# A change to a kernel

A Trainium2 kernel in raw Bass. Each change is traced through the code before it is run; then its result is given, and at the end why.

## The inputs

From the reference program:

~~~python
kernel_name = 'mk_gps_d1_gnn_r8_e88e23'
~~~

The reference program's inputs, by name, type and shape:

~~~text
x: float32 [6250, 256]
src: int32 [100000]
dst: int32 [100000]
L0_gnn_W1: float32 [256, 256]
L0_gnn_att_src1: float32 [4, 64]
L0_gnn_att_dst1: float32 [4, 64]
L0_gnn_b1: float32 [256]
L0_gnn_W2: float32 [256, 256]
L0_gnn_att_src2: float32 [4, 64]
L0_gnn_att_dst2: float32 [4, 64]
L0_gnn_b2: float32 [256]
L0_mix_Wqkv: float32 [1536, 256]
L0_mix_Wout: float32 [256, 512]
L0_mix_bout: float32 [256]
L0_ffn_gate_w: float32 [256, 16]
L0_ffn_gate_b: float32 [16]
L0_ffn_w1: float32 [16, 256, 512]
L0_ffn_b1: float32 [16, 512]
L0_ffn_w2: float32 [16, 512, 256]
L0_ffn_b2: float32 [16, 256]
L0_ffn_gamma: float32 [256]
L0_ffn_beta: float32 [256]
~~~

## The kernel

This version passes the check below. Parts that the changes do not touch are left out, as marked.

~~~python
from contextlib import ExitStack
import numpy as np
import concourse.bass as bass
from concourse import mybir
F32 = mybir.dt.float32
BF16 = mybir.dt.bfloat16
I32 = mybir.dt.int32
U32 = mybir.dt.uint32
ALU = mybir.AluOpType
ACT = mybir.ActivationFunctionType
AX = mybir.AxisListType
ds = bass.ds
P = 128
N = 6250
E = 100000
C = 256
H = 4
CH = C // H
NT = (N + P - 1) // P
# ... lines 20 to 26 left out
GW = C + H
# ... lines 28 to 36 left out
NX = 16
# ... lines 38 to 44 left out
class Chain:
    def __init__(self, eng, sem):
        self.eng, self.sem, self.base, self.n = eng, sem, 0, 0
# ... lines 48 to 51 left out
    def hold(self, ins, tick):
        self.n += 1
        ins.then_inc(self.sem, 1)
        hold(self.eng, self.sem, self.base + self.n, tick)
# ... lines 56 to 77 left out
BUFS = 4
# ... lines 79 to 81 left out
    skewed(eng, NT, BUFS, BUFS, 1, [(o, told(step)) for o, step in stages])
def uses(q, n=NT):
    return len(range(q, n, BUFS))
def later(i, n):
    return not isinstance(i, int) or i >= n
def build(nc, a, out):
# ... lines 88 to 94 left out
    xf_d = scratch("xf_d", ((NT + 1) * P, GW))
    moe_d = scratch("moe_d", ((NT + 1) * P, C))
    spare_d = scratch("spare_d", (2, P, P))
    weights_in = nc.alloc_semaphore(name="weights_in")
    with ExitStack() as top:
        def sb(name, shape, dt=F32, ctx=top):
            return ctx.enter_context(nc.sbuf_tensor(name, shape, dt))
        def stage(program, *args):
            own = []
            def sem(name):
                own.append(nc.alloc_semaphore(name=name))
                return own[-1]
            program(nc, *args, sem)
            nc.clear_and_free_semaphores(own)
            nc.all_engine_barrier()
        ident = sb("ident", [P, P])
        ones = sb("ones", [P, P])
        eps = sb("eps", [P, 1])
# ... lines 113 to 118 left out
        w1 = sb("w1", [P, NX, 2, FF])
        acc = sb("acc", [P, NT + 3, GW])
        extra = acc[:, NT, 0:4 * (NT + 1)].rearrange("p (t c) -> p t c", c=4)
        with ExitStack() as gnn:
            identb = sb("identb", [P, P], BF16, gnn)
            iota = sb("iota", [P, P], BF16, gnn)
            mixM = sb("mixM", [P, 2, C], F32, gnn)
# ... lines 126 to 147 left out
            stage(prepare_edges, a, srcp, ident, identb, ones, iota, eps, code, lower, upper, first_tile, passes)
            spare = w1[:, 14:16].rearrange("p e k f -> p (e k f)")
            ahead = w1[:, 12:16].rearrange("p e k f -> p (e k f)")
            hidden = (a, table[1], ident, dtab, wext1, spare)
            combine = (a, xnT_d, xf_d, moe_d, ident, ones, eps, mixM, hot, extra, w1, weights_in, ahead)
            stage(project_inputs, a, xnT_d, table[0], ident, eps, acc, dtab, dotsT, wkvT, wq, woutT, wext1)
            stage(bounds, 0, ident, ones, acc, dtab, own, peak, parts, wide)
            stage(maxima, 0, srcp, table[0], ident, identb, iota, own, peak, parts, wide, windows)
            stage(gat_edges, 0, srcp, table[0], *edges, attention, hidden)
            stage(bounds, 1, ident, ones, acc, dtab, own, peak, parts, wide)
            stage(maxima, 1, srcp, table[1], ident, identb, iota, own, peak, parts, wide, windows)
            stage(gat_edges, 1, srcp, table[1], *edges, None, combine)
        with ExitStack() as ffn:
            w2 = sb("w2", [P, NX, FF // P, C], F32, ffn)
# ... lines 162 to 168 stand in the diff
        def sb(name, shape, dt=F32):
            return ctx.enter_context(nc.sbuf_tensor(name, shape, dt))
        iota_i = sb("iota_i", [P, P], I32)
# ... lines 172 to 181 left out
        rows = sb("rows", [1, 2 * P])
# ... lines 183 to 192 left out
        ps = ctx.enter_context(nc.psum_tensor("pe_ps", [P, 512], F32))
        ps2 = ctx.enter_context(nc.psum_tensor("pe_ps2", [P, 512], F32))
        s = {n: sem("e_" + n) for n in ("filled", "loaded", "stored", "consts", "steps", "turned", "rowed", "spread", "tiled", "zeroed")}
        block = ctx.enter_context(nc.Block())
# ... lines 197 to 199 left out
        def _(sp):
            sp.dma_start(srcp[0:E].rearrange("(p f) -> p f", p=P // 4), a["src"].rearrange("(p f) -> p f", p=P // 4)).then_inc(s["stored"], 16)
            sp.wait_ge(s["filled"], 3)
            sp.dma_start(srcp[E:NC * CE].rearrange("(p t) -> p t", t=KT), zero_i[0:P - REST, :]).then_inc(s["stored"], 16)
            sp.dma_start(dst_i[:, 0:FULL * KT].rearrange("p (k t) -> p k t", t=KT), whole).then_inc(s["loaded"], 16)
            sp.dma_start(dst_i[0:REST, FULL * KT:NC * KT], part).then_inc(s["loaded"], 16)
            sp.dma_start(by_chunk_i[0:FULL, :], a["dst"][0:FULL * CE].rearrange("(k e) -> k e", e=CE)).then_inc(s["loaded"], 16)
            sp.dma_start(by_chunk_i[FULL:NC, 0:REST * KT], a["dst"][FULL * CE:E].rearrange("(k e) -> k e", k=1)).then_inc(s["loaded"], 16)
            sp.wait_ge(s["stored"], 32)
        @block.gpsimd
        def _(pool):
            pool.memset(ones[:], 1.0)
            pool.memset(eps[:], EPS)
            pool.memset(ident[:], 0.0).then_inc(s["zeroed"], 1)
            pool.iota(iota_i[:], pattern=[[1, P]], base=0, channel_multiplier=0)
            pool.iota(partition_i[:], pattern=[[0, 1]], base=0, channel_multiplier=1)
            pool.wait_ge(s["zeroed"], 1)
            pool.affine_select(out=ident[:], in_=ident[:], compare_op=ALU.not_equal, fill=1.0, base=0,
                               pattern=[[-1, P]], channel_multiplier=1).then_inc(s["consts"], 1)
        @block.vector
        def _(dve):
# ... lines 221 to 228 left out
            dve.wait_ge(s["loaded"], 64)
# ... lines 230 to 238 left out
            dve.wait_ge(s["turned"], 1)
# ... lines 240 to 271 left out
        def _(pe):
            pe.wait_ge(s["consts"], 1)
            pe.wait_ge(s["tiled"], 1)
            pe.transpose(ps[0:1, 0:P], ends[:, 0:1], ident[:])
            pe.transpose(ps[0:1, P:2 * P], ends[:, 1:2], ident[:]).then_inc(s["turned"], 1)
            pe.wait_ge(s["rowed"], 1)
            pe.matmul(ps2[:, 0:2 * NC], ones[0:1, :], spread_row[:].rearrange("o a k -> o (a k)"), start=True, stop=True).then_inc(s["spread"], 1)
def project_inputs(nc, a, xnT_d, table, ident, eps, acc, dtab, dotsT, wkvT, wq, woutT, wext1, sem):
    with ExitStack() as ctx:
        def sb(name, shape, dt=F32):
            return ctx.enter_context(nc.sbuf_tensor(name, shape, dt))
        def pb(name, shape):
            return ctx.enter_context(nc.psum_tensor(name, shape, F32))
# ... lines 285 to 293 left out
        mv = sb("mv", [P, 2, 2])
        rs = sb("rs", [P, 2, 2])
# ... lines 296 to 300 left out
        loaded, steps, turned, moved = sem("i_loaded"), sem("i_steps"), sem("i_turned"), sem("i_moved")
        first_block = ExitStack()
        block = first_block.enter_context(nc.Block())
        @block.sync
        def _(sp):
            sp.dma_start(wext[:, :, 0:C], a["L0_gnn_W1"].rearrange("(k p) n -> p k n", p=P)).then_inc(loaded, 16)
            sp.dma_start(att[:, 0, :], a["L0_gnn_att_src1"].rearrange("(o h) c -> o (h c)", o=1).to_broadcast([P, C])).then_inc(loaded, 16)
            sp.dma_start(att[:, 1, :], a["L0_gnn_att_dst1"].rearrange("(o h) c -> o (h c)", o=1).to_broadcast([P, C])).then_inc(loaded, 16)
            sp.dma_start(wext1[:, :, 0:C], a["L0_gnn_W2"].rearrange("(k p) n -> p k n", p=P)).then_inc(loaded, 16)
            sp.dma_start(att1[:, 0, :], a["L0_gnn_att_src2"].rearrange("(o h) c -> o (h c)", o=1).to_broadcast([P, C])).then_inc(loaded, 16)
            sp.dma_start(att1[:, 1, :], a["L0_gnn_att_dst2"].rearrange("(o h) c -> o (h c)", o=1).to_broadcast([P, C])).then_inc(loaded, 16)
            sp.dma_start(wkv[:], a["L0_mix_Wqkv"][MI:3 * MI, :].rearrange("(k p) c -> p k c", p=P)).then_inc(loaded, 16)
            sp.dma_start(wq, a["L0_mix_Wqkv"][0:MI, :].rearrange("(k p) c -> p k c", p=P)).then_inc(loaded, 16)
            sp.dma_start(wout[:], a["L0_mix_Wout"].rearrange("(k p) c -> p k c", p=P)).then_inc(loaded, 16)
# ... lines 315 to 338 left out
        def _(pe):
            pe.wait_ge(loaded, 144)
            for g in range(6):
                if g:
                    pe.wait_ge(moved, g)
                for j in range(4):
                    if g < 4:
                        kc, q = g // 2, g % 2
                        ins = pe.transpose(psW[:, j * P:(j + 1) * P], wkv[:, 4 * q + j, kc * P:(kc + 1) * P], ident[:])
                    else:
                        ins = pe.transpose(psW[:, j * P:(j + 1) * P], wout[:, g - 4, j * P:(j + 1) * P], ident[:])
                ins.then_inc(turned, 1)
# ... lines 351 to 355 left out
        def _(sp):
            def load(i, q):
                r = rows_of(i)
                if later(i, BUFS):
                    sp.wait_ge(s["xn"], i - BUFS + 1)
                sp.dma_start(x[0:r, q, :], a["x"][ds(i * P, r), :]).then_inc(s[f"x_in{q}"], 16)
            tiles(sp, (0, load))
        @block2.gpsimd
        def _(pool):
            def store_h(i, q):
                pool.wait_ge(s["h_out"], i * 2 + 2)
                pool.dma_start(table[ds(i * P, P), :], acc[:, ds(i, 1), :].rearrange("p o f -> p (o f)")).then_inc(s["h_stored"], 16)
            tiles(pool, (0, store_h))
            pool.wait_ge(s["h_stored"], 16 * NT)
        @block2.vector
        def _(dve):
            first, norm = Chain(dve, s["first"]), Chain(dve, s["norm"])
            def stats(i, q):
# ... lines 374 to 377 left out
            def normalise(i, q):
# ... lines 379 to 386 left out
        def _(act):
            def project(i, q):
# ... lines 389 to 391 left out
            def root(i, q):
                act.wait_ge(s["stats"], i + 1)
                act.activation(rs[:, q % 2, 0:1], mv[:, q % 2, 1:2], ACT.Sqrt, bias=eps[:, 0:1]).then_inc(s["root"], 1)
            def turned(i, q):
# ... lines 396 to 406 left out
        def _(pe):
            def project(i, q):
# ... lines 409 to 414 left out
            def turn(i, q):
# ... lines 416 to 433 left out
def bounds(nc, layer, ident, ones, acc, dtab, own, peak, parts, wide, sem):
    with ExitStack() as ctx:
        def sb(name, shape, dt=F32):
            return ctx.enter_context(nc.sbuf_tensor(f"{name}_{layer}", shape, dt))
# ... lines 438 to 445 left out
        ps = ctx.enter_context(nc.psum_tensor(f"bd_ps{layer}", [P, 512], F32))
        s = {n: sem(f"bd{layer}_{n}") for n in ("steps", "ends", "turned", "diagonal", "spread")}
        block = ctx.enter_context(nc.Block())
# ... lines 449 to 473 left out
        def _(pe):
            pe.wait_ge(s["ends"], 1)
            pe.transpose(ps[0:2 * H, 0:P], ends[:], ident[:]).then_inc(s["turned"], 1)
            pe.wait_ge(s["diagonal"], 1)
            pe.matmul(ps[:, 256:256 + 2 * H], ones[0:2 * H, :], diag[:], start=True, stop=True).then_inc(s["spread"], 1)
# ... lines 479 to 481 left out
def maxima(nc, layer, srcp, table, ident, identb, iota, own, peak, parts, wide, windows, sem):
    with ExitStack() as ctx:
        def sb(name, shape, dt=F32):
            return ctx.enter_context(nc.sbuf_tensor(f"{name}_{layer}", shape, dt))
        def pb(name, shape, dt=F32):
            return ctx.enter_context(nc.psum_tensor(f"{name}_{layer}", shape, dt))
# ... lines 488 to 509 left out
        block = ctx.enter_context(nc.Block())
        def passes_over(eng, begin, step, end=None):
            rounds = eng.value_load(passes[0:1, 0:1], min_val=1, max_val=NT + 1)
# ... lines 513 to 521 left out
        def _(sp):
            def step(g, c):
                sp.wait_ge(s["read"], g + 1)
                sp.dma_start(idx[:], srcp[ds(c * CE, CE)].rearrange("(p t) -> p t", t=KT)).then_inc(s["idx_in"], 16)
            with far(sp):
                passes_over(sp, lambda r: None, step)
        @block.gpsimd
        def _(pool):
            def step(g, c):
                hold(pool, s["idx_in"], g * 16 + 16, s["tick"])
                for k in range(KT):
                    pool.indirect_dma_start(out=G[:, k, :], out_offset=None, in_=table,
                                            in_offset=bass.IndirectOffsetOnAxis(ap=idx[:, k:k + 1], axis=0)).then_inc(s["g_in"], 16)
            with far(pool):
                passes_over(pool, lambda r: None, step)
# ... lines 537 to 585 left out
        def _(act):
            def step(g, c):
                act.wait_ge(s["turned"], g + 1)
                act.activation(hotT[:], psT[:], ACT.Copy).then_inc(s["hotT"], 1)
            with far(act):
                passes_over(act, lambda r: None, step)
# ... lines 592 to 610 left out
def gat_edges(nc, layer, srcp, table, identb, iota, acc, own, peak, parts, windows, attention, last, sem):
    with ExitStack() as ctx:
        def sb(name, shape, dt=F32):
            return ctx.enter_context(nc.sbuf_tensor(f"{name}_{layer}", shape, dt))
        def pb(name, shape, dt=F32):
            return ctx.enter_context(nc.psum_tensor(f"{name}_{layer}", shape, dt))
# ... lines 617 to 633 left out
        if attention:
            xnT_d, eps, wkvT, wq, woutT, zmix, sq, ks, vs, xnT, dotsT, mixM = attention
            a, table_out, ident, dtab, wext, scratch = last
# ... lines 637 to 644 left out
            bias = scratch[:, 2 * C:2 * C + 2]
        else:
            a, xnT_d, xf_d, moe_d, ident, ones, eps, mixM, pair_hot, extra, w1, weights_in, scratch = last
# ... lines 648 to 658 left out
            hidden, xf, xfT, beta, gate = part(C), part(C), part(C), part(C), part(2 * NX).rearrange("p (k e) -> p k e", k=2)
            bias = part(2 * C)
            gbias = part(NX)
            logits = part(NT * NX).rearrange("p (t e) -> p t e", e=NX)
            st, mv, rs = part(6), part(2), part(3)
# ... lines 664 to 679 left out
        s = {n: sem(f"g{layer}_{n}") for n in names}
        block = ctx.enter_context(nc.Block())
        assert NC == 2 * NT
        PER_STORE = 16 if attention else 32
        def chunks(eng, begin, end, *stages):
            rounds = eng.value_load(passes[0:1, 0:1], min_val=1, max_val=NT + 1)
# ... lines 686 to 698 left out
        def nothing(r):
            pass
        def new_pass(eng):
            return lambda r: hold(eng, s["pass"], r * 2 + 2, s["tick"])
        def new_dest(eng):
            return lambda r: hold(eng, s["dests"], r + 1, s["tick"])
        def both_new(eng):
            def begin(r):
                new_pass(eng)(r)
                new_dest(eng)(r)
            return begin
        def dest_of(eng, i):
            return eng.value_load(dest[0:1, ds(i, 1)], min_val=0, max_val=NT + 2)
        @block.sync
        def _(sp):
            def load(g, c, q, par, use):
                sp.wait_ge(s["logits"], g + 1)
                sp.dma_start(idx[:, q, :], srcp[ds(c * CE, CE)].rearrange("(p t) -> p t", t=KT)).then_inc(s[f"idx_in{q}"], 16)
            sp.sem_inc(s["stored"], PER_STORE)
            if attention:
                for kc in range(2):
                    sp.dma_start(bias[:, kc:kc + 1], a["L0_gnn_b1"][kc * P:(kc + 1) * P].rearrange("(p o) -> p o", o=1)).then_inc(s["constants"], 16)
                def load_x(t, i, b, use):
# ... lines 722 to 751 stand in the diff
            steps = Chain(pool, s["dest_steps"])
            def dests():
                pool.tensor_scalar(dest[:], iota[0:1, 0:NT], behind[:, 0:1], float(NT + 2), ALU.add, ALU.min).then_inc(s["dests"], 1)
            def gather(g, c, q, par, use):
                pool.wait_ge(s[f"idx_in{q}"], 16 * use + 16)
                hold(pool, s["added"], g + 1, s["tick"])
# ... lines 758 to 760 left out
            def next_dests(r):
                hold(pool, s["stored"], r * (PER_STORE * NT) + PER_STORE * (NT + 1), s["tick"])
                pool.tensor_scalar(behind[:], behind[:], -SPREAD, None, ALU.add).then_inc(s["dest_steps"], 1)
                hold(pool, s["dest_steps"], r + 2, s["tick"])
# ... lines 765 to 771 left out
        def _(dve):
            dve.sem_inc(s["logits"], SLOTS)
            dve.sem_inc(s["target_read"], 1)
            dve.sem_inc(s["acc"], 4)
            dve.tensor_copy(code_r[:], code[:]).then_inc(s["pass"], 1)
            dve.tensor_copy(window_tile[:], first_tile[:]).then_inc(s["pass"], 1)
            dve.tensor_tensor(own[:], own[:], peak[:], ALU.subtract).then_inc(s["own"], 1)
# ... lines 779 to 788 left out
            def one_hot(g, c, q, par, use):
                for k in range(KT):
                    dve.tensor_scalar(hot[:, q, k, :], iota[:], code_r[:, ds(c * KT + k, 1)], None, ALU.is_equal).then_inc(s["hot"], 1)
# ... lines 792 to 798 stand in the diff
                dve.wait_ge(s["target_read"], g + 2)
                dve.wait_ge(s[f"g_in{q}"], 16 * KT * use + 16 * KT)
# ... lines 801 to 806 stand in the diff
                dve.tensor_tensor(f, f, w, ALU.mult).then_inc(s["scaled"], 1)
            def gain(g, c, q, par, use):
                first = dve.value_load(window_tile[0:1, ds(c, 1)], min_val=0, max_val=NT)
                dve.wait_ge(s["added"], g + 1 + SLOTS)
                for half_of, mask in enumerate((lower, upper)):
                    dve.wait_ge(s["acc"], g * 2 + 4)
                    into = acc[:, ds(first + half_of, 1), :].rearrange("p o f -> p (o f)")
                    dve.scalar_tensor_tensor(into, psA[:, par, 0:GW], mask[:, ds(c, 1)], into, ALU.mult, ALU.add).then_inc(s["acc"], 1)
            def denominators(t, i, b, use):
# ... lines 816 to 818 left out
                hold(dve, s["acc"], t * 4 + (8 if isinstance(i, int) and i == NT - 1 else 10), s["tick"])
                d = dest_of(dve, i)
                dve.reciprocal(rden[:], acc[:, ds(d, 1), C:GW].rearrange("p o h -> p (o h)")).then_inc(s["rden"], 1)
            def next_pass(r):
# ... lines 823 to 829 left out
            if attention:
                def sums(t, i, b, use):
                    dve.wait_ge(s["squared"], t + 1)
                    dve.tensor_reduce(ss[:, 0, :], sq.rearrange("p a (g d) -> p (a g) d", d=MD), AX.X, ALU.add).then_inc(s["kvsum"], 1)
                def keys(t, i, b, use):
                    key.at(t * 2)
                    dve.wait_ge(s["kvroot"], t + 1)
                    key.link(dve.reciprocal(ss[:, 2, :], ss[:, 1, :]))
                    key.link(dve.tensor_tensor(rkv[:], ss[:, 2, 0:MH], ss[:, 2, MH:2 * MH], ALU.mult))
                    dve.wait_ge(s["dots"], t + SLOTS)
                    dve.tensor_tensor(ks.rearrange("p (g d) -> p g d", d=MD), psKV[:, 0, :].rearrange("p (g d) -> p g d", d=MD),
                                      rkv[:].rearrange("p (g d) -> p g d", d=1).to_broadcast([P, MH, MD]), ALU.mult).then_inc(s["ks"], 1)
# ... lines 842 to 848 stand in the diff
                        dve.tensor_scalar(dotsT[h * MD:(h + 1) * MD, hp, h * MD:(h + 1) * MD], psM[h * MD:(h + 1) * MD, hp * P + h * MD:hp * P + (h + 1) * MD],
                                          1.0 / N, None, ALU.mult).then_inc(s["end"], 1)
# ... lines 851 to 853 left out
                dve.tensor_copy(mixM[:].rearrange("p k f -> p (k f)"), psM[:, 0:2 * C])
            else:
                steps = Chain(dve, s["end"])
                def stats(t, i, b, use):
                    hold(dve, s["mixed"], t + 1 + SLOTS, s["tick"])
                    dve.bn_stats(st, psY[:, 0:C]).then_inc(s["halves"], 1)
                    hold(dve, s["halves"], t + 1, s["tick"])
                    dve.bn_aggr(mv, st).then_inc(s["moments"], 1)
                def with_beta(t, i, b, use):
                    d = dest_of(dve, i)
                    dve.wait_ge(s["yb"], t + 1)
                    dve.tensor_tensor(acc[:, ds(d, 1), 0:C].rearrange("p o f -> p (o f)"), psY[:, 0:C], beta, ALU.add).then_inc(s["yb"], 1)
                def scales(t, i, b, use):
                    dve.wait_ge(s["root"], t + 1)
                    dve.reciprocal(rs[:, 1:2], rs[:, 0:1]).then_inc(s["inverse"], 1)
                    dve.wait_ge(s["inverse"], t + 1)
# ... lines 870 to 879 stand in the diff
                for k in range(2):
                    l = masked if k else logits
# ... lines 882 to 889 left out
                dve.tensor_tensor(gap[:], top[:, :, 1], top[:, :, 0], ALU.subtract).then_inc(s["gap"], 1)
                dve.wait_ge(s["exp"], 1)
                steps.link(dve.tensor_scalar(one[:], gap[:], 1.0, None, ALU.add))
                steps.link(dve.reciprocal(one[:], one[:]))
# ... lines 894 to 899 left out
        def _(act):
# ... lines 901 to 904 left out
            def floats(g, c, q, par, use):
                act.wait_ge(s["hot"], g * KT + KT)
                act.wait_ge(s["added"], g + 1)
                act.activation(hotf[:, q, :, :], hot[:, q, :, :], ACT.Copy).then_inc(s["hotf"], 1)
            def turned(g, c, q, par, use):
                act.wait_ge(s["turned"], g + 1)
                act.activation(hotT[:, q, :, :], psT[:], ACT.Copy).then_inc(s["hotT"], 1)
            def exps(g, c, q, par, use):
# ... lines 913 to 915 left out
            def divide(t, i, b, use):
# ... lines 917 to 924 left out
            if attention:
                def squares(t, i, b, use):
# ... lines 927 to 930 left out
                    act.wait_ge(s["dots"], t + 1)
                    act.activation(vs[b], psKV[:, 1, :], ACT.Copy).then_inc(s["vs"], 1)
                def roots(t, i, b, use):
                    act.wait_ge(s["kvsum"], t + 2)
                    act.activation(ss[:, 1, :], ss[:, 0, :], ACT.Sqrt, bias=eps[:, 0:1], scale=1.0 / MD).then_inc(s["kvroot"], 1)
                def relu(t, i, b, use):
                    act.wait_ge(s["fin_turned"], t + 2)
                    act.wait_ge(s["projected"], t + 1)
                    for kc in range(2):
                        ins = act.activation(hidT[:, kc, :], psF[:, kc * P:(kc + 1) * P], ACT.Relu, bias=bias[:, kc:kc + 1])
                    ins.then_inc(s["relu"], 1)
                def copies(t, i, b, use):
                    d = dest_of(act, i)
                    act.wait_ge(s["projected"], t + 2)
                    act.wait_ge(s["stored"], t * 16 + 16)
# ... lines 946 to 955 stand in the diff
                def root(t, i, b, use):
                    act.wait_ge(s["moments"], t + 1)
                    act.activation(rs[:, 0:1], mv[:, 1:2], ACT.Sqrt, bias=eps[:, 0:1]).then_inc(s["root"], 1)
                def normalise(t, i, b, use):
                    act.wait_ge(s["scale"], t + 1)
                    act.wait_ge(s["fin_turned"], t + 1)
                    act.wait_ge(s["stored"], t * 32 + 32)
                    act.activation(xf, psY[:, 0:C], ACT.Identity, bias=rs[:, 2:3], scale=rs[:, 1:2]).then_inc(s["xf"], 1)
                def xf_turned(t, i, b, use):
                    act.wait_ge(s["fin_turned"], t + 2)
                    act.wait_ge(s["gated"], t + 1)
                    act.activation(xfT, psX[:, 0:2 * P], ACT.Copy).then_inc(s["xfT"], 1)
# ... lines 968 to 977 stand in the diff
        def _(pe):
            pe.sem_inc(s["added"], SLOTS)
            pe.sem_inc(s["fin_turned"], 1)
            def targets(g, c, q, par, use):
# ... lines 982 to 984 left out
                if attention and later(c, 1):
                    pe.wait_ge(s["scaled"], g)
                for k in range(KT):
                    ins = pe.matmul(psD[:, 2 * k:2 * k + 2, :, :].rearrange("p g c h -> p (g c h)"), hotT[:, q, k, :], dwin[:, q, :], start=True, stop=True)
                ins.then_inc(s["targets"], 1)
            def turn(g, c, q, par, use):
# ... lines 991 to 994 left out
                ins.then_inc(s["turned"], 1)
            def add(g, c, q, par, use):
                pe.wait_ge(s["hotf"], g + 1)
                pe.wait_ge(s["scaled"], g + 1)
# ... lines 999 to 1002 left out
            if attention:
                def values(t, i, b, use):
# ... lines 1005 to 1009 left out
                def keys(t, i, b, use):
# ... lines 1011 to 1014 left out
                def dots(t, i, b, use):
# ... lines 1016 to 1018 left out
                    for hp in range(4):
                        ins = pe.matmul(psM[:, hp * P:(hp + 1) * P], vs[b][0:r, hp * P:(hp + 1) * P], ks[0:r, hp * P:(hp + 1) * P],
                                        start=(not later(i, 1) and hp == 0), stop=(r == LAST), skip_group_check=True)
                    ins.then_inc(s["dots"], 1)
                def fin_turn(t, i, b, use):
                    pe.wait_ge(s["hidden"], t + 2)
                    pe.wait_ge(s["out"], t * 2 + 4)
                    for kc in range(2):
                        ins = pe.transpose(psF[:, kc * P:(kc + 1) * P], hidden[:, kc * P:(kc + 1) * P], ident[:])
                    ins.then_inc(s["fin_turned"], 1)
                def project(t, i, b, use):
                    pe.wait_ge(s["relu"], t + 1)
                    for kc in range(2):
                        ins = pe.matmul(psF[:, 0:HW], hidT[:, kc, :], wext[:, kc, :], start=(kc == 0), stop=(kc == 1))
                    ins.then_inc(s["projected"], 1)
                pe.sem_inc(s["dots"], SLOTS)
# ... lines 1035 to 1041 stand in the diff
                ins.then_inc(s["end"], 1)
                pe.wait_ge(s["end"], 10)
                for kc in range(2):
# ... lines 1045 to 1047 left out
            else:
                def mix(t, i, b, use):
                    pe.wait_ge(s[f"x_in{b}"], 32 * use + 32)
                    pe.wait_ge(s["hidden"], t + 2)
                    pe.wait_ge(s["xf"], t + 1)
                    for kc in range(2):
                        pe.matmul(psY[:, 0:C], xnT[b][:, kc * P:(kc + 1) * P], mixM[:, kc, :], start=(kc == 0), stop=False)
                    pe.matmul(psY[:, 0:C], ident[:], x[b], start=False, stop=False)
                    pe.matmul(psY[:, 0:C], ones[0:1, :], bias[0:1, 0:C], start=False, stop=False)
                    pe.matmul(psY[:, 0:C], ident[:], hidden, start=False, stop=True).then_inc(s["mixed"], 1)
                def fin_turn(t, i, b, use):
                    pe.wait_ge(s["xf"], t + 2)
                    pe.wait_ge(s["xfT"], t + 1)
                    for kc in range(2):
                        ins = pe.transpose(psX[:, kc * P:(kc + 1) * P], xf[:, kc * P:(kc + 1) * P], ident[:])
                    ins.then_inc(s["fin_turned"], 1)
                def gates(t, i, b, use):
                    pe.wait_ge(s["xfT"], t + 2)
                    pe.wait_ge(s["gate_logits"], t + 1)
                    for kc in range(2):
                        ins = pe.matmul(psG[:, 0:NX], xfT[:, kc * P:(kc + 1) * P], gate[:, kc, :], start=(kc == 0), stop=(kc == 1))
# ... lines 1069 to 1077 stand in the diff
            return ctx.enter_context(nc.sbuf_tensor(name, shape, dt))
        GROUP = 3
        groups = [range(g, min(g + GROUP, NT)) for g in range(0, NT, GROUP)]
        rest = w1e[:].rearrange("p a k f -> p (a k f)")[:, NT * 2 * NX:]
        b1, across, before, number = rest[0:NX * FF // P, 0:P], rest[:, P:2 * P], rest[:, 2 * P:3 * P], rest[:, 3 * P:3 * P + NT]
# ... lines 1083 to 1085 left out
        total, carry = (work[:, o:o + size].rearrange("p (e t) -> p e t", t=NT) for o in (size, 2 * size))
# ... lines 1087 to 1108 left out
        ps = [ctx.enter_context(nc.psum_tensor(f"ops{n}", [P, 512], F32)) for n in range(4)]
# ... lines 1110 to 1112 left out
        s = {n: sem("o_" + n) for n in ("consts", "steps", "both", "ranked", "pads", "slots", "places", "tokens", "listed", "b1", "b1T", "extra",
                                        "upto", "column", "past", "owner")}
        block = ctx.enter_context(nc.Block())
# ... lines 1116 to 1118 left out
        def _(sp):
            sp.dma_start(xf_d.rearrange("(t p) c -> p t c", p=P)[:, :, C:GW], extra).then_inc(s["extra"], 16)
            sp.wait_ge(s["extra"], 16)
        @block.scalar
        def _(act):
            act.dma_start(b1, a["L0_ffn_b1"].rearrange("e (k p) -> (e k) p", p=P)).then_inc(s["b1"], 16)
            act.dma_start(w1[:, NX - 4:NX, :, :], a["L0_ffn_w1"][NX - 4:NX].rearrange("e (k p) f -> p e k f", p=P)).then_inc(weights_in, 16)
            for e in range(0, NX, 4):
                act.dma_start(w2[:, e:e + 4, :, :], a["L0_ffn_w2"][e:e + 4].rearrange("e (k p) f -> p e k f", p=P)).then_inc(weights_in, 16)
            act.wait_ge(s["b1T"], 1)
            act.activation(b1T[:].rearrange("p e k -> p (e k)"), psB[:, 0:NX * FF // P], ACT.Copy)
            for g, group in enumerate(groups):
                act.wait_ge(s["places"], g + 1)
                for m, i in enumerate(group):
                    pair = places[:, g % 2, 2 * m:2 * m + 2, :]
                    act.activation(pair, pair, ACT.Copy, scale=number[:, i:i + 1]).then_inc(s["tokens"], 1)
        @block.gpsimd
        def _(pool):
            pool.memset(before, 1.0).then_inc(s["pads"], 1)
            pool.iota(across_i[:], pattern=[[1, P]], base=0, channel_multiplier=0).then_inc(s["consts"], 1)
            pool.iota(number_i[:], pattern=[[P, NT]], base=1, channel_multiplier=1).then_inc(s["consts"], 1)
            pool.wait_ge(s["pads"], 1)
            pool.affine_select(out=before, in_=before, compare_op=ALU.is_gt, fill=0.0, base=0,
                               pattern=[[1, P]], channel_multiplier=-1).then_inc(s["consts"], 1)
# ... lines 1143 to 1234 left out
def experts(nc, a, xf_d, moe_d, spare_d, ident, expert, expert_f, token, landed, w1, w1e, w2, b1T, acc, weights_in, sem):
    with ExitStack() as ctx:
        def sb(name, shape, dt=F32):
            return ctx.enter_context(nc.sbuf_tensor(name, shape, dt))
        def pb(name):
            return ctx.enter_context(nc.psum_tensor(name, [P, 2, 512], F32))
# ... lines 1241 to 1244 left out
        scaled = sb("xscaled", [P, 2, C])
# ... lines 1246 to 1251 left out
        block = ctx.enter_context(nc.Block())
# ... lines 1253 to 1259 left out
        def _(sp):
            def bias(j, q):
                e = expert_of(sp, j)
                if later(j, 2):
                    sp.wait_ge(s["o"], j - 1)
                sp.dma_start(b2[:, q % 2, :], a["L0_ffn_b2"][ds(e, 1), :].to_broadcast([P, C])).then_inc(s[f"b2_{q % 2}"], 16)
            pairs(sp, (0, bias))
        @block.scalar
        def _(act):
            def turned(j, q):
                act.wait_ge(s["turned"], j + 1)
                if later(j, 2):
                    act.wait_ge(s["hid_ps"], j - 1)
                act.activation(xT[:, q % 2, :, :].rearrange("p k f -> p (k f)"), psX[:, q % 2, 0:2 * P], ACT.Copy).then_inc(s["xT"], 1)
            def weights(j, q):
# ... lines 1275 to 1277 left out
                act.activation(w1e[:, q % 2, :, :].rearrange("p k f -> p (k f)"), w1[:, ds(e, 1), :, :].rearrange("p o k f -> p (o k f)"), ACT.Copy).then_inc(s["w1e"], 1)
            def scale(j, q):
                act.wait_ge(s["o"], j + 1)
                if later(j, 2):
                    act.wait_ge(s[f"summed{q % 2}"], (j - q % 2) * 8 + 16)
                act.activation(scaled[:, q % 2, :], o[:, q % 2, 0:C], ACT.Copy, scale=weight[:, ds(j, 1)]).then_inc(s["scaled"], 1)
# ... lines 1284 to 1286 left out
        def _(dve):
# ... lines 1288 to 1293 left out
            def relu(j, q):
# ... lines 1295 to 1309 left out
            def result(j, q):
                dve.wait_ge(s["o_ps"], j + 1)
                dve.wait_ge(s[f"b2_{q % 2}"], (j - q % 2) * 8 + 16)
                if later(j, 2):
                    dve.wait_ge(s["scaled"], j - 1)
# ... lines 1315 to 1318 left out
        def _(pe):
            def turn(j, q):
# ... lines 1321 to 1325 left out
                ins.then_inc(s["turned"], 1)
# ... lines 1327 to 1347 left out
        def _(pool):
            def gather(j, q):
                hold(pool, s["source"], j + 1, s["tick"])
                pool.indirect_dma_start(out=x[:, q, :], out_offset=None, in_=xf_d,
                                        in_offset=bass.IndirectOffsetOnAxis(ap=source[:, q:q + 1], axis=0)).then_inc(s[f"x{q}"], 16)
            def add(j, q):
                all_before = [pool.value_load(landed[0:1, b, ds(j, 1)], min_val=16, max_val=8 * XT + 32) for b in range(2)]
                pool.wait_ge(s["scaled"], j + 1)
                pool.wait_ge(s["target"], j + 1)
                for b in range(2):
                    hold(pool, s[f"summed{b}"], all_before[b], s["tick"])
                pool.indirect_dma_start(out=moe_d, out_offset=bass.IndirectOffsetOnAxis(ap=target[:, q % 2:q % 2 + 1], axis=0),
                                        in_=scaled[:, q % 2, :], in_offset=None, compute_op=ALU.add).then_inc(s[f"summed{q % 2}"], 16)
            for b in range(2):
                pool.dma_start(spare_d[b], ident[:]).then_inc(s[f"summed{b}"], 16)
# ... lines 1363 to 1381 stand in the diff
            return lambda i, q, u: step(i, q)
        def deep(eng, *stages):
            skewed(eng, NT, DEEP, DEEP, 1, [(o, told(step)) for o, step in stages])
        @block.sync
        def _(sp):
# ... lines 1387 to 1393 stand in the diff
        def _(pool):
            def store(i, q):
                r = rows_of(i)
                pool.wait_ge(s["o"], i + 1)
                pool.dma_start(out[ds(i * P, r), :], o[0:r, q, :]).then_inc(s[f"out{q}"], 16)
            deep(pool, (0, store))
            for q in range(DEEP):
                pool.wait_ge(s[f"out{q}"], 16 * len(range(q, NT, DEEP)))
        @block.scalar
        def _(act):
# ... lines 1404 to 1415 stand in the diff
                dve.wait_ge(s[f"moe{q}"], (i - q) * 2 + 16)
# ... lines 1417 to 1441 stand in the diff
def kernel(**inputs):
    import numpy as _np
# ... lines 1444 to 1448 left out
    for name in _INS:
        array = _np.ascontiguousarray(inputs[name])
        arrays[f"in_{name}"] = array
        args[name] = nc.dram_tensor(f"in_{name}", array.shape, _mybir.dt.from_np(array.dtype), kind="ExternalInput").ap()
# ... lines 1453 to 1456 left out
~~~

## The check

Each version is built for the chip and then run in the instruction-level simulator with its race detector on. The run must end, and the outputs must be finite and agree with the reference within bounds. A version can fail by a data race, a semaphore race, a deadlock, NaN or inf, wrong values, a read of memory that it has not written, or a refusal by the build. The simulator fills memory that was never written with NaN and refuses most reads of bytes that still belong to an earlier tile.

## Change 1, to the kernel above

~~~diff
--- before.py
+++ after.py
@@ -162,7 +162,7 @@
             b1T = sb("b1T", [P, NX, FF // P], F32, ffn)
             stage(order, a, xf_d, ident, ones, hot, extra, token, expert_f, expert, landed, acc, w1, w1e, w2, b1T, weights_in)
             stage(experts, a, xf_d, moe_d, spare_d, ident, expert, expert_f, token, landed, w1, w1e, w2, b1T, acc, weights_in)
-        stage(finish, a, moe_d, out, eps, acc)
+        stage(finish, a, moe_d, out, eps, ident, acc)
     nc.clear_and_free_semaphores([weights_in])
 def prepare_edges(nc, a, srcp, ident, identb, ones, iota, eps, code, lower, upper, first_tile, passes, sem):
     with ExitStack() as ctx:
@@ -722,30 +722,21 @@
                     sp.wait_ge(s["values_ps"], t + 1)
                     sp.wait_ge(s["keys_ps"], t + 1)
                     sp.dma_start(xnT[b], xnT_d[ds(i, 1), :, :].rearrange("o p f -> (o p) f")).then_inc(s[f"xn_in{b}"], 16)
-                def store(t, i, b, use):
-                    d = dest_of(sp, i)
-                    sp.wait_ge(s["out"], t * 2 + 6)
-                    sp.dma_start(table_out[ds(i * P, P), :], acc[:, ds(d, 1), :].rearrange("p o f -> p (o f)")).then_inc(s["stored"], 16)
-                rounds = chunks(sp, both_new(sp), nothing, (0, load), (0, load_x, True), (8, store, True))
+                rounds = chunks(sp, new_pass(sp), nothing, (0, load), (1, load_x, True))
             else:
                 sp.dma_start(bias[0:1, 0:C], a["L0_gnn_b2"].rearrange("(o c) -> o c", o=1)).then_inc(s["constants"], 16)
                 sp.dma_start(bias[0:1, C:2 * C], a["L0_mix_bout"].rearrange("(o c) -> o c", o=1)).then_inc(s["constants"], 16)
                 sp.dma_start(beta, a["L0_ffn_beta"].rearrange("(o c) -> o c", o=1).to_broadcast([P, C])).then_inc(s["constants"], 16)
                 sp.dma_start(gate, a["L0_ffn_gate_w"].rearrange("(k p) e -> p k e", p=P)).then_inc(s["constants"], 16)
+                for rows in (xf_d, moe_d):
+                    sp.dma_start(rows[NT * P:(NT + 1) * P, 0:C], mixM[:, 0, :]).then_inc(s["constants"], 16)
                 sp.dma_start(gbias, a["L0_ffn_gate_b"].rearrange("(o e) -> o e", o=1).to_broadcast([P, NX])).then_inc(s["constants"], 16)
                 def load_x(t, i, b, use):
                     n = rows_of(i)
                     sp.wait_ge(s["mixed"], t + 1)
                     sp.dma_start(x[b][0:n, :], a["x"][ds(i * P, n), :]).then_inc(s[f"x_in{b}"], 16)
                     sp.dma_start(xnT[b], xnT_d[ds(i, 1), :, :].rearrange("o p f -> (o p) f")).then_inc(s[f"x_in{b}"], 16)
-                def store(t, i, b, use):
-                    sp.wait_ge(s["xf"], t + 2)
-                    sp.dma_start(xf_d[ds(i * P, P), 0:C], xf).then_inc(s["stored"], 16)
-                    sp.dma_start(moe_d[ds(i * P, P), :], xf).then_inc(s["stored"], 16)
-                rounds = chunks(sp, both_new(sp), nothing, (0, load), (3, load_x, True), (8, store, True))
-                for rows in (xf_d, moe_d):
-                    sp.dma_start(rows[NT * P:(NT + 1) * P, 0:C], xf).then_inc(s["constants"], 16)
-                sp.wait_ge(s["constants"], 112)
+                rounds = chunks(sp, new_pass(sp), nothing, (0, load), (6, load_x, True))
             hold(sp, s["stored"], rounds * (PER_STORE * NT) + PER_STORE, s["tick"])
         @block.gpsimd
         def _(pool):
@@ -792,7 +783,7 @@
                 tile = dve.value_load(window_tile[0:1, ds(c, 1)], min_val=0, max_val=NT)
                 chain.at(g * STEPS)
                 blend(dve, chain, dwin[:, q, :], half[:, q, :], parts, tile, lower[:, ds(c, 1)], upper[:, ds(c, 1)]).then_inc(s["dwin"], 1)
-            def weigh(g, c, q, par, use):
+            def edge_logits(g, c, q, par, use):
                 logit.at(g * 2)
                 dve.wait_ge(s["targets"], g + 1)
                 dve.tensor_reduce(both[:], (psD if attention else psD[:]).rearrange("p k c h -> p k h c"), AX.X, ALU.add).then_inc(s["target_read"], 1)
@@ -801,6 +792,7 @@
                 logit.link(dve.tensor_tensor(z[:], target, G[:, q, :, C:GW], ALU.add))
                 logit.link(dve.scalar_tensor_tensor(z[:], z[:], SLOPE, z[:], ALU.mult, ALU.max))
                 dve.tensor_tensor(t[:], z[:], maximum, ALU.subtract).then_inc(s["logits"], 1)
+            def edge_scale(g, c, q, par, use):
                 dve.wait_ge(s["weights"], g * 2 + 2)
                 f = G[:, q, :, 0:C].rearrange("p k (h c) -> p k h c", h=H)
                 w = psW[:, 0:KT * H].rearrange("p (k h c) -> p k h c", k=KT, c=1).to_broadcast([P, KT, H, CH])
@@ -842,7 +834,7 @@
                 key = Chain(dve, s["key"])
                 dve.sem_inc(s["kvsum"], 1)
                 dve.sem_inc(s["ks"], 1)
-                rounds = chunks(dve, both_new(dve), next_pass, (0, one_hot), (4, keys, True), (1, weigh), (2, gain), (4, denominators, True), (3, sums, True))
+                rounds = chunks(dve, both_new(dve), next_pass, (1, edge_logits), (0, one_hot), (6, keys, True), (1, edge_scale), (3, gain), (5, denominators, True), (5, sums, True))
                 hold(dve, s["dots"], rounds * NT + SLOTS, s["tick"])
                 for hp in range(4):
                     for h in range(2):
@@ -870,10 +862,10 @@
                     dve.scalar_tensor_tensor(rs[:, 2:3], mv[:, 0:1], -1.0, rs[:, 1:2], ALU.mult, ALU.mult).then_inc(s["scale"], 1)
                 dve.wait_ge(s["number"], 1)
                 steps.link(dve.tensor_copy(number[:], number_i[:]))
-                dve.wait_ge(s["constants"], 80)
+                dve.wait_ge(s["constants"], 112)
                 dve.tensor_tensor(bias[0:1, 0:C], bias[0:1, 0:C], bias[0:1, C:2 * C], ALU.add).then_inc(s["bias"], 1)
                 dve.memset(acc[:, NT + 2, :], 4.0).then_inc(s["yb"], 1)
-                rounds = chunks(dve, both_new(dve), next_pass, (0, one_hot), (7, scales, True), (1, weigh), (2, gain), (4, denominators, True), (6, stats, True), (6, with_beta, True))
+                rounds = chunks(dve, both_new(dve), next_pass, (1, edge_logits), (0, one_hot), (8, scales, True), (1, edge_scale), (3, gain), (5, denominators, True), (7, stats, True), (7, with_beta, True))
                 hold(dve, s["gate_logits"], rounds * NT + 1, s["tick"])
                 steps.link(dve.tensor_tensor(logits, logits, gbias.rearrange("p (t e) -> p t e", t=1).to_broadcast([P, NT, NX]), ALU.add))
                 wide = number[:].rearrange("p (t e) -> p t e", t=1).to_broadcast([P, NT, NX])
@@ -946,10 +938,14 @@
                     act.wait_ge(s["hidden"], t + (2 if isinstance(i, int) and i == NT - 1 else 3))
                     act.activation(acc[:, ds(d, 1), :].rearrange("p o f -> p (o f)"), psF[:, 0:GW], ACT.Copy).then_inc(s["out"], 1)
                     act.activation(dtab[:, ds(d, 1), :].rearrange("p o f -> p (o f)"), psF[:, GW:HW], ACT.Copy).then_inc(s["out"], 1)
+                def store(t, i, b, use):
+                    d = dest_of(act, i)
+                    act.wait_ge(s["out"], t * 2 + 6)
+                    act.dma_start(table_out[ds(i * P, P), :], acc[:, ds(d, 1), :].rearrange("p o f -> p (o f)")).then_inc(s["stored"], 16)
                 act.sem_inc(s["vs"], 1)
                 act.sem_inc(s["out"], 4)
                 act.wait_ge(s["constants"], 32)
-                chunks(act, new_dest(act), nothing, (4, roots, True), (5, divide, True), (0, floats), (0, turned), (3, squares, True), (1, exps), (6, relu, True), (7, copies, True))
+                chunks(act, new_dest(act), nothing, (9, store, True), (6, roots, True), (1, exps), (0, floats), (0, turned), (6, divide, True), (5, squares, True), (7, relu, True), (8, copies, True))
             else:
                 for e in range(0, NX - 4, 4):
                     act.dma_start(w1[:, e:e + 4, :, :], a["L0_ffn_w1"][e:e + 4].rearrange("e (k p) f -> p e k f", p=P)).then_inc(weights_in, 16)
@@ -968,10 +964,14 @@
                 def gates(t, i, b, use):
                     act.wait_ge(s["gated"], t + 2)
                     act.activation(logits[:, ds(i, 1), :].rearrange("p o f -> p (o f)"), psG[:, 0:NX], ACT.Copy).then_inc(s["gate_logits"], 1)
+                def store(t, i, b, use):
+                    act.wait_ge(s["xf"], t + 2)
+                    act.dma_start(xf_d[ds(i * P, P), 0:C], xf).then_inc(s["stored"], 16)
+                    act.dma_start(moe_d[ds(i * P, P), :], xf).then_inc(s["stored"], 16)
                 act.sem_inc(s["xf"], 1)
                 act.sem_inc(s["xfT"], 1)
                 act.sem_inc(s["gate_logits"], 1)
-                chunks(act, new_dest(act), nothing, (7, root, True), (11, gates, True), (9, xf_turned, True), (5, divide, True), (0, floats), (0, turned), (1, exps), (7, normalise, True))
+                chunks(act, new_dest(act), nothing, (9, store, True), (8, root, True), (1, exps), (0, floats), (0, turned), (12, gates, True), (10, xf_turned, True), (6, divide, True), (8, normalise, True))
                 act.wait_ge(s["gap"], 1)
                 act.activation(gap[:], gap[:], ACT.Exp).then_inc(s["exp"], 1)
         @block.tensor
@@ -1035,7 +1035,7 @@
                 pe.sem_inc(s["values_ps"], SLOTS)
                 pe.sem_inc(s["keys_ps"], SLOTS)
                 pe.sem_inc(s["projected"], 1)
-                chunks(pe, nothing, nothing, (5, dots, True), (1, targets), (0, turn), (7, project, True), (6, fin_turn, True), (2, add), (1, values, True), (2, keys, True))
+                chunks(pe, nothing, nothing, (1, targets), (8, project, True), (0, turn), (7, fin_turn, True), (7, dots, True), (2, add), (3, values, True), (4, keys, True))
                 pe.wait_ge(s["end"], 8)
                 for hp in range(4):
                     ins = pe.matmul(psKV[:, hp // 2, (hp % 2) * C:(hp % 2 + 1) * C], dotsT[:, hp, :], woutT[:, hp, :], start=True, stop=True)
@@ -1069,9 +1069,9 @@
                     ins.then_inc(s["gated"], 1)
                 pe.sem_inc(s["mixed"], SLOTS)
                 pe.sem_inc(s["gated"], 1)
-                pe.wait_ge(s["constants"], 80)
+                pe.wait_ge(s["constants"], 112)
                 pe.wait_ge(s["bias"], 1)
-                chunks(pe, nothing, nothing, (8, fin_turn, True), (6, mix, True), (10, gates, True), (1, targets), (0, turn), (2, add))
+                chunks(pe, nothing, nothing, (1, targets), (7, mix, True), (11, gates, True), (0, turn), (9, fin_turn, True), (2, add))
 def order(nc, a, xf_d, ident, ones, hot, extra, token, expert_f, expert, landed, acc, w1, w1e, w2, b1T, weights_in, sem):
     with ExitStack() as ctx:
         def sb(name, shape, dt=F32):
@@ -1363,19 +1363,21 @@
             pairs(pool, (0, gather), (6, add))
             for b in range(2):
                 pool.wait_ge(s[f"summed{b}"], 16 * len(range(b, XT, 2)) + 16)
-def finish(nc, a, moe_d, out, eps, acc, sem):
+def finish(nc, a, moe_d, out, eps, ident, acc, sem):
     with ExitStack() as ctx:
         def sb(name, shape, dt=F32):
             return ctx.enter_context(nc.sbuf_tensor(name, shape, dt))
         DEEP = 8
         gamma = sb("gamma", [P, C])
         moe = sb("fmoe", [P, DEEP, C])
-        unit = sb("funit", [P, BUFS, C])
+        centred = sb("fcentred", [P, BUFS, C])
+        inverse = sb("finverse", [P, BUFS, P])
         st = sb("fst", [P, BUFS, 6])
         mv = sb("fmv", [P, BUFS, 2])
-        rs = sb("frs", [P, BUFS, 3])
+        rs = sb("frs", [P, BUFS, 2])
         o = sb("fo", [P, DEEP, C])
-        s = {n: sem("f_" + n) for n in ("loaded", "halves", "inverse", "scaled", "stats", "root", "scale", "unit", "o", "tick")}
+        ps = ctx.enter_context(nc.psum_tensor("fps", [P, BUFS, 512], F32))
+        s = {n: sem("f_" + n) for n in ("loaded", "halves", "stats", "root", "reciprocal", "centred", "inverse", "summed", "o", "tick")}
         s.update({f"{n}{q}": sem(f"f_{n}{q}") for n in ("moe", "out") for q in range(DEEP)})
         block = ctx.enter_context(nc.Block())
         def told(step):
@@ -1387,7 +1389,7 @@
             sp.dma_start(gamma[:], a["L0_ffn_gamma"].rearrange("(o e) -> o e", o=1).to_broadcast([P, C])).then_inc(s["loaded"], 16)
             def load(i, q):
                 if later(i, DEEP):
-                    sp.wait_ge(s["unit"], i - DEEP + 1)
+                    sp.wait_ge(s["centred"], i - DEEP + 1)
                 sp.dma_start(moe[:, q, :], moe_d[ds(i * P, P), :]).then_inc(s[f"moe{q}"], 16)
             deep(sp, (0, load))
         @block.gpsimd
@@ -1404,12 +1406,17 @@
             def root(i, q):
                 act.wait_ge(s["stats"], i + 1)
                 act.activation(rs[:, q % BUFS, 0:1], mv[:, q % BUFS, 1:2], ACT.Sqrt, bias=eps[:, 0:1]).then_inc(s["root"], 1)
-            def unit_rows(i, q):
-                act.wait_ge(s["scale"], i + 1)
+            def copy(i, q):
+                act.wait_ge(s["summed"], i + 1)
+                if later(i, DEEP):
+                    act.wait_ge(s[f"out{q}"], (i - q) * 2)
+                act.activation(o[:, q, :], ps[:, q % BUFS, 0:C], ACT.Copy).then_inc(s["o"], 1)
+            def invert(i, q):
+                act.wait_ge(s["reciprocal"], i + 1)
                 if later(i, BUFS):
-                    act.wait_ge(s["scaled"], i - BUFS + 1)
-                act.activation(unit[:, q % BUFS, :], moe[:, q, :], ACT.Identity, bias=rs[:, q % BUFS, 2:3], scale=rs[:, q % BUFS, 1:2]).then_inc(s["unit"], 1)
-            deep(act, (3, unit_rows), (1, root))
+                    act.wait_ge(s["summed"], i - BUFS + 1)
+                act.activation(inverse[:, q % BUFS, :], ident[:], ACT.Copy, scale=rs[:, q % BUFS, 1:2]).then_inc(s["inverse"], 1)
+            deep(act, (4, copy), (1, root), (2, invert))
         @block.vector
         def _(dve):
             def stats(i, q):
@@ -1417,25 +1424,32 @@
                 dve.bn_stats(st[:, q % BUFS, :], moe[:, q, :]).then_inc(s["halves"], 1)
             def moments(i, q):
                 if later(i, BUFS):
-                    dve.wait_ge(s["unit"], i - BUFS + 1)
+                    dve.wait_ge(s["root"], i - BUFS + 1)
+                    dve.wait_ge(s["centred"], i - BUFS + 1)
                 hold(dve, s["halves"], i + 1, s["tick"])
                 dve.bn_aggr(mv[:, q % BUFS, :], st[:, q % BUFS, :]).then_inc(s["stats"], 1)
+            def centre(i, q):
+                dve.wait_ge(s["stats"], i + 1)
+                if later(i, BUFS):
+                    dve.wait_ge(s["summed"], i - BUFS + 1)
+                dve.scalar_tensor_tensor(centred[:, q % BUFS, :], moe[:, q, :], mv[:, q % BUFS, 0:1], gamma[:], ALU.subtract, ALU.mult).then_inc(s["centred"], 1)
             def invert(i, q):
                 dve.wait_ge(s["root"], i + 1)
-                dve.reciprocal(rs[:, q % BUFS, 1:2], rs[:, q % BUFS, 0:1]).then_inc(s["inverse"], 1)
-            def shift(i, q):
-                dve.wait_ge(s["inverse"], i + 1)
-                dve.scalar_tensor_tensor(rs[:, q % BUFS, 2:3], mv[:, q % BUFS, 0:1], -1.0, rs[:, q % BUFS, 1:2], ALU.mult, ALU.mult).then_inc(s["scale"], 1)
-            def times_gamma(i, q):
-                dve.wait_ge(s["unit"], i + 1)
-                if later(i, DEEP):
-                    dve.wait_ge(s[f"out{q}"], (i - q) * 2)
-                dve.tensor_tensor(o[:, q, :], unit[:, q % BUFS, :], gamma[:], ALU.mult).then_inc(s["scaled"], 1)
-            def add_y(i, q):
-                dve.wait_ge(s["scaled"], i + 1)
-                dve.tensor_tensor(o[:, q, :], o[:, q, :], acc[:, ds(i, 1), 0:C].rearrange("p o f -> p (o f)"), ALU.add).then_inc(s["o"], 1)
+                if later(i, BUFS):
+                    dve.wait_ge(s["inverse"], i - BUFS + 1)
+                dve.reciprocal(rs[:, q % BUFS, 1:2], rs[:, q % BUFS, 0:1]).then_inc(s["reciprocal"], 1)
             dve.wait_ge(s["loaded"], 16)
-            deep(dve, (1, moments), (4, times_gamma), (0, stats), (2, invert), (2, shift), (5, add_y))
+            deep(dve, (1, moments), (0, stats), (2, invert), (2, centre))
+        @block.tensor
+        def _(pe):
+            def total(i, q):
+                if later(i, BUFS):
+                    pe.wait_ge(s["o"], i - BUFS + 1)
+                pe.matmul(ps[:, q % BUFS, 0:C], ident[:], acc[:, ds(i, 1), 0:C].rearrange("p o f -> p (o f)"), start=True, stop=False)
+                pe.wait_ge(s["centred"], i + 1)
+                pe.wait_ge(s["inverse"], i + 1)
+                pe.matmul(ps[:, q % BUFS, 0:C], inverse[:, q % BUFS, :], centred[:, q % BUFS, :], start=False, stop=True).then_inc(s["summed"], 1)
+            deep(pe, (2, total))
 _INS = ["x", "src", "dst", "L0_gnn_W1", "L0_gnn_att_src1", "L0_gnn_att_dst1", "L0_gnn_b1", "L0_gnn_W2", "L0_gnn_att_src2",
         "L0_gnn_att_dst2", "L0_gnn_b2", "L0_mix_Wqkv", "L0_mix_Wout", "L0_mix_bout", "L0_ffn_gate_w", "L0_ffn_gate_b",
         "L0_ffn_w1", "L0_ffn_b1", "L0_ffn_w2", "L0_ffn_b2", "L0_ffn_gamma", "L0_ffn_beta"]
~~~

### Trace

1. The diff, hunk by hunk.
- Top level: `finish` also receives `ident`.
- gat_edges, sync: both `store` stages leave this queue. `load_x` moves 0→1 and 3→6. The padding rows of `xf_d` and `moe_d` are now filled from `mixM[:, 0, :]` before the loop, and `both_new` becomes `new_pass`.
- Vector: `weigh` is split into `edge_logits` and `edge_scale`. `gain` moves 2→3 and the tile stages shift. `constants` is awaited at 112.
- Scalar: `store` arrives at offset 9 and the stages are reordered. Tensor: the same, and `constants` at 112.
- `finish`: `unit` is replaced by `centred`, `inverse` and the four-bank PSUM tensor `fps`. A PE stage `total` is new, and the scalar engine copies to `o`.

2. What units do the tile offsets use? `acc` starts at 4 and `gain(g)` leaves it at 2g+6. `denominators(t)` waits for 4t+10, which is gain(2t+2). In the old order gain(2t+2) is in slot 2t+4, which matches tile slot 2t+o with o=4. So tile t at offset o runs in slot 2t+o. The loop helper itself is left out. The new pair is gain(2t+2) in slot 2t+5 and denominators in 2t+5, listed after it. The last tile needs only 4t+8.

3. Constants. Layer 1 issues bias, bias, beta, gate, two padding rows and gbias: 7·16 = 112. Both printed waiters ask for the full 112, so no partial count is met. The removed `sp.wait_ge(s["constants"], 112)` had also guarded the padding rows; the vector and tensor waits now do. `mixM` is written whole by `dve.tensor_copy(mixM[:]...)` in an earlier stage, and `nc.all_engine_barrier()` stands between. It is finite fp32 [P, 256], the right shape for the padding rows, and those rows are not part of the output range.

4. Store on scalar, attention. `out` starts at 4 and copies(t) leaves 2t+6, exactly what `store` awaits. copies(t) waits for `stored` ≥ 16t+16: the sync increment of 16 plus t stores. store(t-1) is in slot 2t+7 and copies(t) in 2t+8. For t=0 only the 16 is needed; for t=48, 784 = 16+48·16. Sync drops `new_dest`, but it no longer reads `dest`. Scalar keeps `new_dest`, and the pool's next change of `dest` follows `hold(pool, s["stored"], ...)`.

5. Store, layer 1. `xf` starts at 1 and normalise(t) leaves t+2. store(t) waits for that in slot 2t+9. normalise(t), slot 2t+8, needs store(t-1) from slot 2t+7 through 32t+32. Two DMAs share the count, but the full count is awaited before the next pair, so an early part of a later pair cannot fill it.

6. Could the first slots' edge order deadlock? In slot u PE begins with targets(u-1), using results of slot u-1. Vector runs edge_logits(u-1), then one_hot(u). Scalar runs exps(u-1) after those logits, then floats(u). PE turn(u) follows one_hot(u), scalar turned(u) follows it, and edge_scale(u-1) awaits exps. Slot 1 therefore goes targets(0), logits(0), exps(0), scale(0). PE add(u-2) needs edge_scale(u-2) from slot u-1; gain(u-3) needs add from slot u-1. No edge points forward.

7. Does the split expose a buffer? `z` and `t` are rewritten by edge_logits(g+1), after edge_scale(g), which waited for `weights` 2g+2. In attention PE still waits for `scaled` ≥ g before targets(g), so `psD` cannot be overwritten under `psW`. `f` and `w` are defined inside `edge_scale`.

8. Attention tile stages. values 2t+3, keys on PE 2t+4, squares 2t+5, sums 2t+5, roots 2t+6, vector keys 2t+6, dots 2t+7. Vector keys waits dots(t-1), slot 2t+5. fin_turn(t) 2t+7 needs copies(t-1), slot 2t+6; relu(t) 2t+7 needs it and project(t-1), slot 2t+6. project(t) and copies(t) are in 2t+8. copies(t) also needs divide(t+1), in slot 2t+8: scalar lists divide before copies. `ss[:, 0, :]` is rewritten by sums(t+1) only after vector keys(t) awaited the root that read it.

9. Layer 1 tile stages. divide 2t+6, load_x 2t+6, mix 2t+7, stats and with_beta 2t+7, root and scales 2t+8, normalise 2t+8, fin_turn 2t+9, xf_turned 2t+10, PE gates 2t+11, scalar gates 2t+12. mix(t) needs normalise(t-1), slot 2t+6. In slot 2t+8 scalar's root precedes exps and vector's scales precedes edge_scale, so root needs only stats from 2t+7. normalise(t) needs fin_turn(t-1), slot 2t+7. fin_turn(t) needs xf_turned(t-1), slot 2t+8. At 2t+10 scalar gates(t-1) needs PE gates(t-1), slot 2t+9. All are met.

10. `finish`, ring reuse. Tile 4 reuses slot 0 of the four-deep buffers. mv: moments(4) waits root and centred ≥ 1. rs column 0: scalar invert(0), which waited reciprocal(0), stands before root(4). rs column 1: reciprocal(4) waits inverse ≥ 1. `inverse` and `centred`: both wait summed ≥ 1. PSUM bank 0: total(4) waits `o` ≥ 1, the copy out of it, so the copy and the matmul never share the bank. `moe` is eight deep: load(8) waits centred ≥ 1, and centre(0) waited stats, so bn_stats(0) has read it. `o`: copy(8) waits out0 ≥ 16.

11. `finish`, order. PE total(u-2) waits `o` of u-6 (scalar slot u-2), centred(u-2) (vector slot u) and inverse(u-2) (scalar slot u). Scalar invert(u-2) waits reciprocal(u-2), vector slot u, which waits root(u-2), scalar slot u-1. Scalar copy(u-4) waits summed from PE slot u-2. Last tile 48: slots 48 to 52, no cycle. A copy at i=4 would wait at most for (4-4)·2 = 0, harmless.

12. `finish`, arithmetic. The group is `start=True, stop=False` with ident and acc, then `start=False, stop=True` with inverse and centred, 256 fp32 columns in a 2 KiB bank. The Trainium skill (PSUM) says the first matmul clears the bits of its bank and quadrants and the next adds; each open group has its own bank. The result is y + diag(1/std)·(moe-mean)·gamma, the old formula.

13. Does 0·NaN enter through tile 48, whose valid rows number 106? The contraction covers 128 rows. `with_beta` writes all rows of acc from psY, and the passing mix already contracts x and hidden over all 128 rows, so a NaN there would have spread to valid rows. moe rows come from full 128-row stores of xf. The square root has `eps` as bias, so the reciprocal stays finite.

14. Operands and space. PE reads SBUF fp32 on both sides; scalar reads PSUM and writes SBUF; vector subtracts a [P, 1] scalar from SBUF. `inverse` adds 2 KiB while w2 is freed; four banks fit after the earlier contexts close. `ident` remains in the top context and no printed line after its setup writes it.

15. Weighing. No cycle or unprotected reuse appears. The riskiest new access is total(i) overwriting a bank that scalar may still read, closed by `pe.wait_ge(s["o"], i - BUFS + 1)`; next are the scalar-queued stores, closed by `act.wait_ge(s["out"], t * 2 + 6)` and `act.wait_ge(s["xf"], t + 2)`. What remains is the unseen loop helper and left-out waits. The expectation is a pass.

Verdict before the run: it passes the check (chance of passing: 84 in 100).

### Result

The version passed the check. It also gave the right result on a Trainium2 chip.

## Why change 1 passed

A near version failed with a data race:

~~~text
RaceCondition: Single-core race (core 0)
WRITE(w1) without proper synchronization with prior op READ(w1) that updates g1_constants to 112, but this WRITE only waited on g1_constants >= 80 since its last clear or decrement (32 increments before that are not counted). The prior op is SDMA packets on HWDGE queue of SP (qSPDynamicHW) engines 0,1,2,3,4,5,6,7,8,9,10,11,12,13,14,15 (#415 on engine 0).
Prior Instruction I-9138 :  SP DMACopy out=[dt.float32@moe_d_set+1605632:[[256, 128], [1, 256]]] in=[dt.float32@w1_set+14080:[[16384, 128], [1, 256]]] queue=qSPDynamicHW mode=Copy oob_is_err=True cce_op=AluOpType.bypass single_packet=False ant_dge_precooked=True  update:S[g1_constants]+=16
[cut]
~~~

From that version to this one (the hunks that bear on the fault; one other is left out):

~~~diff
--- before.py
+++ after.py
@@ -729,4 +729,6 @@
                 sp.dma_start(beta, a["L0_ffn_beta"].rearrange("(o c) -> o c", o=1).to_broadcast([P, C])).then_inc(s["constants"], 16)
                 sp.dma_start(gate, a["L0_ffn_gate_w"].rearrange("(k p) e -> p k e", p=P)).then_inc(s["constants"], 16)
+                for rows in (xf_d, moe_d):
+                    sp.dma_start(rows[NT * P:(NT + 1) * P, 0:C], mixM[:, 0, :]).then_inc(s["constants"], 16)
                 sp.dma_start(gbias, a["L0_ffn_gate_b"].rearrange("(o e) -> o e", o=1).to_broadcast([P, NX])).then_inc(s["constants"], 16)
                 def load_x(t, i, b, use):
@@ -735,9 +737,5 @@
                     sp.dma_start(x[b][0:n, :], a["x"][ds(i * P, n), :]).then_inc(s[f"x_in{b}"], 16)
                     sp.dma_start(xnT[b], xnT_d[ds(i, 1), :, :].rearrange("o p f -> (o p) f")).then_inc(s[f"x_in{b}"], 16)
-                rounds = chunks(sp, nothing, nothing, (0, load), (6, load_x, True))
-                sp.wait_ge(s["xf"], 2)
-                for rows in (xf_d, moe_d):
-                    sp.dma_start(rows[NT * P:(NT + 1) * P, 0:C], xf).then_inc(s["constants"], 16)
-                sp.wait_ge(s["constants"], 112)
+                rounds = chunks(sp, new_pass(sp), nothing, (0, load), (6, load_x, True))
             hold(sp, s["stored"], rounds * (PER_STORE * NT) + PER_STORE, s["tick"])
         @block.gpsimd
@@ -865,5 +863,5 @@
                 dve.wait_ge(s["number"], 1)
                 steps.link(dve.tensor_copy(number[:], number_i[:]))
-                dve.wait_ge(s["constants"], 80)
+                dve.wait_ge(s["constants"], 112)
                 dve.tensor_tensor(bias[0:1, 0:C], bias[0:1, 0:C], bias[0:1, C:2 * C], ALU.add).then_inc(s["bias"], 1)
                 dve.memset(acc[:, NT + 2, :], 4.0).then_inc(s["yb"], 1)
@@ -1072,5 +1070,5 @@
                 pe.sem_inc(s["mixed"], SLOTS)
                 pe.sem_inc(s["gated"], 1)
-                pe.wait_ge(s["constants"], 80)
+                pe.wait_ge(s["constants"], 112)
                 pe.wait_ge(s["bias"], 1)
                 chunks(pe, nothing, nothing, (1, targets), (7, mix, True), (11, gates, True), (0, turn), (9, fin_turn, True), (2, add))
~~~

The easiest place to break was moving the stores off the sync queue. Earlier, `store` on sync waited `sp.wait_ge(s["xf"], t + 2)` for every tile, so padding DMAs reading `xf` after the loop followed the last `act.activation(xf, ...)`. Once `store` is on scalar, that protection is gone.

The near version kept `xf` as the source behind only `sp.wait_ge(s["xf"], 2)`. `xf` starts at 1, so 2 means the first normalise is done. Sync also waits for `mixed` in `load_x`, which follows the earlier normalises but not the last ones, so these can still rewrite `xf` while the DMA reads it. The message names that read: `w1_set+14080` into `moe_d_set+1605632` (49·128·256), raising `g1_constants` to 112. The writer had only waited for 80. It is likely a normalise; the cut message does not name it.

This version reads `mixM[:, 0, :]`, which no printed line of this stage writes, and vector and tensor wait for 112 (7·16). The deciding rule comes from the message: a rewrite must be ordered after the DMA read. The Trainium skill's DMA page agrees that only the full completion count means all the data has landed. The near version also had `nothing` where `new_pass(sp)` stands; the message ties nothing to that.

The trace in hindsight. The forecast was right. Step 3 decided it: seven DMAs give 112, both waiters ask for it, and `mixM` is finished before the barrier. It did not say why `xf` could no longer be the source right after the loop, namely that sync's loop no longer waits for every normalise. Recounted: 784 for tile 48, 106 valid rows, 2 KiB for `inverse`. The slot arithmetic of steps 2 and 4 to 11 rests on the left-out loop helper. The pass settles these doubts for the simulator, and the chip gave the right result.

To carry over. When a store stage moves to another queue, check every DMA left behind that reads the same buffer: the moved wait may have been all that ordered it after the last write. A wait for the first write does not cover a buffer rewritten for each tile.
